# A change to a kernel

A Trainium2 kernel in raw Bass. Each change is traced through the code before it is run; then its result is given, and at the end why.

## The inputs

From the reference program:

~~~python
kernel_name = 'mk_adaln_d2_jaxref_r8_3f3a02'
~~~

The reference program's inputs, by name, type and shape:

~~~text
L0_attn_x: float32 [16, 256, 128]
L0_attn_Wq: float32 [128, 128]
L0_attn_bq: float32 [128]
L0_attn_Wk: float32 [128, 128]
L0_attn_bk: float32 [128]
L0_attn_Wv: float32 [128, 128]
L0_attn_bv: float32 [128]
L0_attn_Wo: float32 [128, 128]
L0_attn_bo: float32 [128]
L0_attn_dp_w1: float32 [128, 64]
L0_attn_dp_b1: float32 [64]
L0_attn_ln_g: float32 [64]
L0_attn_ln_b: float32 [64]
L0_attn_dp_w2: float32 [64, 1]
L0_attn_dp_b2: float32 [1]
L0_attn_g_w1: float32 [1, 16]
L0_attn_g_b1: float32 [16]
L0_attn_g_w2: float32 [16, 1]
L0_attn_g_b2: float32 [1]
L0_ffn_Wq: float32 [128, 128]
L0_ffn_bq: float32 [128]
L0_ffn_Wk: float32 [128, 128]
L0_ffn_bk: float32 [128]
L0_ffn_Wv: float32 [128, 128]
L0_ffn_bv: float32 [128]
L0_ffn_Wo: float32 [128, 128]
L0_ffn_bo: float32 [128]
L0_ffn_Wg: float32 [128, 8]
L0_ffn_bg: float32 [8]
L0_ffn_W1: float32 [8, 128, 512]
L0_ffn_b1: float32 [8, 512]
L0_ffn_W2: float32 [8, 512, 128]
L0_ffn_b2: float32 [8, 128]
L0_c: float32 [16, 128]
L0_wmod: float32 [128, 768]
L1_attn_qkv_w: float32 [384, 128]
L1_attn_qkv_b: float32 [384]
L1_attn_kn_g: float32 [8]
L1_attn_kn_b: float32 [8]
L1_attn_vn_g: float32 [8]
L1_attn_vn_b: float32 [8]
L1_attn_temperature: float32 [16, 1, 1]
L1_attn_attn_bias: float32 [16, 8, 8]
L1_attn_p1_w: float32 [128, 128]
L1_attn_p1_b: float32 [128]
L1_attn_p2_w: float32 [128, 128]
L1_attn_p2_b: float32 [128]
L1_ffn_w_router: float32 [128, 8]
L1_ffn_w1: float32 [8, 128, 512]
L1_ffn_w2: float32 [8, 512, 128]
L1_ffn_bias: float32 [1, 1, 128]
L1_c: float32 [16, 128]
L1_wmod: float32 [128, 768]
~~~

## The kernel

This version passes the check below. Parts that the changes do not touch are left out, as marked.

~~~python
from contextlib import ExitStack
import itertools
import numpy as np
import concourse.bass as bass
from concourse import mybir
F32 = mybir.dt.float32
F32R = mybir.dt.float32r
BF16 = mybir.dt.bfloat16
I32 = mybir.dt.int32
ALU = mybir.AluOpType
ACT = mybir.ActivationFunctionType
X_AXIS = mybir.AxisListType.X
B, S, C = 16, 256, 128
P = 128
QUAD = P // 4
TOK = B * S
NT = TOK // P
# ... lines 18 to 23 left out
CHUNK = 512
NCH = TOK // CHUNK
CT = CHUNK // P
BPC = CHUNK // S
# ... lines 28 to 37 left out
GT = CHUNK // HID
LG = CT
RG = LG
QR = 4
# ... lines 42 to 44 left out
IH = HEADS // 2
# ... lines 46 to 59 left out
def apart(b):
    n = b // BPC
    return [(("up", n + 2, 0, FC - 1), "pe")] if b % BPC and n + 2 < NCH else []
# ... lines 63 to 71 left out
def write_queue(n, w, h):
    return "act" if (n, w, h) == (0, 1, 0) else "sp"
def pieces_done(n, w):
    return ("proj", n, w) if n < CUT_BY_DVE else ("cut", n, w)
SIGNALS = {
# ... lines 77 to 79 left out
    "val": ("value", "pe dve"), "proj": ("project", "pe act dve"), "rest": ("cut", "pool"), "cut": ("cut", "act pool"), "write": ("write", ""),
# ... lines 81 to 83 left out
    "stack": ("stack", ""), "max": ("max", "pe dve"), "mrow": ("max", "pe act dve"),
    "exp": ("exp", "pe act"), "pv": ("pv", "pe"), "oc": ("turn", "act"), "turn": ("turn", "pe dve"),
    "bg": ("fill", ""),
# ... lines 87 to 90 left out
    "mg_t": ("gates", "pe act"), "mg_w": ("write", ""), "mg_r": ("fetch", ""),
# ... lines 92 to 95 left out
    "wraw": ("weights", ""), "wt": ("weights", "pe dve"), "wc": ("weights", "dve"), "blk": ("weights", "pool dve"),
# ... lines 97 to 111 left out
        self.pool, self.at, self.before = pool, at, ()
class Step:
    def __init__(self, name, work, after, rank, chain, urgent, opens, closes, then):
        self.name, self.rank, self.chain, self.urgent = name, rank, chain, urgent
        self.opens, self.closes, self.then = opens, closes, then
        self.parts = [(e, float(us)) for e, us in (part.split(":") for part in work.split())]
        self.after = list(after)
class Plan:
# ... lines 120 to 129 left out
    def step(self, *name, work="", after=(), rank=0.0, chain=None, urgent=0.0, opens=(),
             closes=(), then=None, **held):
        assert name not in self.steps, name
        if chain is not None and self.hurried is not None and self.hurried <= chain[0] <= self.hurried + 1:
            urgent += 8.0
        self.steps[name] = Step(name, work, after, rank, chain, urgent, opens, closes, then)
        if chain is not None:
            self.chain_left[chain] = self.chain_left.get(chain, 0) + 1
        for key, buffer in held.items():
            self.held[name, key] = buffer
        return name
# ... lines 141 to 178 left out
    def run(self):
# ... lines 180 to 208 left out
        def start(now):
            for e in list(queues):
                while e == "dma" or busy.get(e, 0.0) <= now:
                    queue = queues[e]
                    ranked = e == "pe"
                    for entry in sorted(queue, key=lambda q: (q[2].rank, q[1]) if ranked else (q[0] - q[2].urgent, q[2].rank, q[1])):
# ... lines 215 to 221 left out
                    if e != "dma":
# ... lines 223 to 226 left out
                    if e != "dma":
# ... lines 228 to 258 left out
def order_steps():
# ... lines 260 to 267 left out
    gated, last_pv = ("gv_v", NT // GT - 1), ("pv", B - 1, 5)
    for name, us in (("conds_in", 3.5), ("x_0", 5), ("cols_in", 7), ("mod_0", 7), ("weights", 8.5), ("bias", 10), ("x_1", 12), ("rows", 21),
                     ("x_2", 18)):
        p.step(name, work=f"dma:{us}")
    p.step("loads", work="sp:15")
    p.step("x_3", work="sp:.6 dma:6", after=[("stack", 1, 1)])
    p.step("pads", work="pool:5.5")
    p.step("masks", work="pool:11.5", after=[("pads",)])
    p.step("late", work="pool:4.2 dma:6", after=[("masks",), (("exp", 0, 0), "pe")])
# ... lines 277 to 285 left out
    for l in range(2):
        bank = p.buffer("bank")
        p.step("mod", l, work="pe:2.75 dve:1.15", urgent=9, after=[("silu",), ("mod_0",) if l == 0 else ("wmod1",)], rank=-9,
               opens=[(0, bank)], closes=[(1, bank)], bank=bank)
    p.step("wmod1", work="sp:.6 dma:6", after=[(("mod", 0), "pe"), ("stack", 1, 1)])
    p.step("bo", work="dve:.3", after=[("mod", 0), ("cols",)])
    def statistics(l, second, g, after, chain=None, rank=0.0, us=3.2):
# ... lines 293 to 301 left out
    for g, (t0, t1) in enumerate(FIRST):
        for b in range(t0 // TPB, t1 // TPB):
            ahead = [(("exp", b - LEAD, 0), "pe")] if b >= LEAD else [(("exp", 0, 0), "pe")] if g > 2 else [("proj", 0, 1)] if g > 1 else [("mod", 0)] if g else []
            p.step("moment", b, work="dve:.85", urgent=3 if g == 1 else -8 if g == 2 else BACK, after=[(f"x_{b * TPB // (NT // 4)}",), *ahead])
        p.step("stat", 0, 0, g, work="dve:2", urgent=4 if g == 1 else BACK, after=[("moment", b) for b in range(t0 // TPB, t1 // TPB)])
    for b in range(B):
        normalise(0, 0, b, 60 * (b - 4) + 4, pool="early")
        bank = p.buffer("bank")
        p.step("val", b, work="pe:1.2 dve:.55" if b < 4 else "pe:.75 dve:.48", urgent=6 if b < 4 else 0, after=[("ln_t", 0, 0, b), ("center",)] + ([(("proj", 0, 1), "pe")] if b < BPC else []),
               rank=60 * (b - 3) + 4,
               opens=[(0, bank)], closes=[(1, bank)], bank=bank)
    for n in range(NCH):
        for w in range(2):
            bank, tile = p.buffer("bank"), p.buffer("early")
            needs = [("ln_t", 0, 0, b) for b in range(BPC * n, BPC * n + BPC)] + [("head_cols",)] + ([("write", n - 1, w, h) for h in range(BPC)] if n else [])
            if n < CUT_BY_DVE:
                p.step("proj", n, w, work="pe:1.85 act:1.3 dve:1.9", urgent=3, after=needs, rank=60 * (BPC * n - 3) + 4,
                       opens=[(0, bank), (0, tile)], closes=[(1, bank), (2, tile)], bank=bank, tmp=tile)
            else:
                p.step("proj", n, w, work="pe:.9 act:1.15", urgent=3, after=needs, rank=60 * (BPC * n - 3) + 4,
                       opens=[(0, bank), (0, tile)], closes=[(1, bank)], bank=bank, tmp=tile)
                p.step("rest", n, w, work="pool:1.2", urgent=3, after=[("proj", n, w)], tmp=tile)
                p.step("cut", n, w, work="act:.53 pool:1.15", urgent=3, after=[("rest", n, w)], closes=[(1, tile)], tmp=tile)
            for h in range(BPC):
                p.step("write", n, w, h, work=f"{write_queue(n, w, h)}:1.5 dma:2.2", urgent=3 if n == 0 else 0, after=[pieces_done(n, w)])
    for n in range(NT // GT):
        tile = p.buffer("early")
        p.step("gv_q", n, work="act:.63", urgent=2 if n else 12, after=[("val", b) for b in range(n * GT // TPB, (n + 1) * GT // TPB)],
               opens=[(0, tile)], tmp=tile)
        p.step("gv_s", n, work="dve:3", urgent=0 if n else 8, after=[("gv_q", n)], tmp=tile)
        p.step("gv_a", n, work="pool:3.7", urgent=4 if n else 8, after=[("gv_s", n), ("rows",)], tmp=tile)
        p.step("gv_g", n, work="act:2", urgent=4 if n else 8, after=[("gv_a", n)], tmp=tile)
        p.step("gv_w", n, work="pool:1.3", urgent=4 if n else 8, after=[("gv_g", n)], tmp=tile)
        p.step("gv_d", n, work="dve:1.5", urgent=4 if n else 8, after=[("gv_w", n)], tmp=tile)
        p.step("gv_h", n, work="act:.35", urgent=4 if n else 8, after=[("gv_d", n)], tmp=tile)
        p.step("gv_r", n, work="dve:.55", urgent=4 if n else 8, after=[("gv_h", n)], closes=[(0, tile)], tmp=tile)
        p.step("gv_t", n, work="act:1.6", urgent=4 if n else 8, after=[("gv_r", n)])
        p.step("gv_v", n, work="pool:2.35", urgent=4 if n else 8, after=[("gv_t", n)])
# ... lines 340 to 346 stand in the diff
            p.step("max", b, u, work=f"pe:{.52 if u < 2 else .42} dve:1.2", urgent=8 if b == 0 else 2, after=[("stack", b, 0), ("stack", b, 1), ("masks",)] + ([(("mrow", b - 2), "pe")] if b >= 2 else []), rank=10 * (6 * b + u - ROWS_AT) + 3,
                   opens=[(0, pair)], closes=[(1, pair)], pair=pair)
        bank = p.buffer("bank")
        p.step("mrow", b, work="pe:.32 act:.32 dve:.42 sp:1.15 dma:2.2", urgent=9 if b < 2 else 6, after=[("max", b, u) for u in range(6)]
               + ([("mrow", b - 2)] if b >= 2 else []), rank=10 * (6 * b - 4), opens=[(0, bank)], closes=[(2, bank)], bank=bank)
        for h in range(2):
            sums = p.buffer("bank")
            for v in range(3 * h, 3 * h + 3):
                u, pair, probs = EXPS[v], p.buffer("pair"), p.buffer("probs")
                p.step("exp", b, u, work=f"pe:{.42 if u < 4 else .52} act:.93", after=[("mrow", b)], rank=10 * (6 * b + v),
                       opens=[(0, pair), (0, probs)], closes=[(1, pair)], pair=pair, probs=probs)
                p.step("pv", b, v, work="pe:.5", after=[("exp", b, u), ("gv_v", (TPB * b + u // 4) // GT)]
                       + ([("pv", b, v - 1)] if v % 3 else []), rank=10 * (6 * b + v + 2) + 5,
                       opens=[(0, sums)] if v % 3 == 0 else [], closes=[(0, probs)], sums=sums, probs=probs)
            tile, bank = p.buffer("turned"), p.buffer("bank")
            p.step("oc", b, h, work="act:.53", after=[("pv", b, 3 * h + 2)], opens=[(0, tile)], closes=[(0, sums)], sums=sums,
                   turned=tile)
            p.step("turn", b, h, work="pe:.5 dve:.45", after=[("oc", b, h)], rank=10 * (6 * b + 3 * h + 6) + 1, opens=[(0, bank)],
# ... lines 365 to 372 left out
        def change(now):
            for i in ids:
                p.pools[pool][i] = users
        return change
    p.step("wmod_over", after=[(("mod", 1), "pe")], then=found("probs", (11,), ((("mod", 1), "pe"),)))
    early_over = [pieces_done(NCH - 1, 1), pieces_done(NCH - 1, 0), ("gv_r", NT // GT - 1), *[("ln_t", 0, 0, b) for b in range(B)]]
    values_over = [gated, *[("gv_a", n) for n in range(NT // GT)]]
    p.step("values_over", after=values_over,
           then=found("probs", (5, 6, 7), ((gated, "pool"),)))
    p.step("more_tiles", after=values_over, then=found("tmp", (8, 9), ((gated, "pool"),)))
    p.step("tiles_over", after=[*[("turn", B - 1, h) for h in range(2)], last_pv])
    for pool, i, ids in (("probs", 2, (4, 5)), ("turned", 6, (6,)), ("turned", 7, (7,))):
        tile = p.buffer(pool, i)
        p.step("tile_over", i, after=[("tiles_over",)], then=lend(pool, i, "tmp", ids))
    for n in range(2):
        p.step("bg", n, work="sp:.5 dma:10", after=early_over)
    for n in range(2, 4):
        tiles = [p.buffer("probs", i) for i in (2 * n + 4, 2 * n + 5)]
# ... lines 391 to 397 stand in the diff
               rank=rank, chain=chain, opens=[(0, bank), (0, tile)], closes=[(1, bank)], bank=bank, tmp=tile)
        bank, tile2 = p.buffer("bank"), p.buffer("tmp")
        p.step("po_w", n, work="pe:.88 act:.92", after=[("po_t", n)], rank=rank, chain=chain, opens=[(0, bank), (0, tile2)],
               closes=[(0, tile), (1, bank)], bank=bank, src=tile, tmp=tile2)
        bank = p.buffer("bank")
        p.step("po_x", n, work="pe:.5 dve:.62", after=[("po_w", n)], rank=rank, chain=chain, opens=[(0, bank)],
               closes=[(0, tile2), (1, bank)], bank=bank, src=tile2)
        statistics(0, 1, n, [("po_x", n)], chain, rank)
    def one(kind, b, work, after, rank, chain, tile=None, closes=(), **held):
        bank = p.buffer("bank")
        if tile is not None:
            held["tmp"] = tile
        p.step(kind, b, work=work, after=after, rank=rank, chain=chain,
               opens=[(0, bank)] + ([(0, tile)] if tile is not None else []),
               closes=[(1, bank)] + [(0, t) for t in closes], bank=bank, **held)
    def mixture_attention(b, rank, chain):
        normalise(0, 1, b, rank, chain, after=[("late",)])
        kq, kv, kp, kt = (p.buffer("tmp") for _ in range(4))
# ... lines 416 to 424 left out
        one("mx_a", b, "pe:.87 dve:.4", [("mx_t", b), ("mx_v", b)] + values_over + ([last_pv] if b >= 4 else []), rank, chain,
            None, [kt, kv], src=kt, val=kv)
    def mixture_gates(n, rank, chain):
# ... lines 428 to 432 left out
        p.step("mg_w", n, work="sp:.6 dma:2.2", after=[("mg_t", n)])
        for h in range(NE // GHELD):
            p.step("mg_r", n, h, work="sp:.6 dma:5", after=[("mg_w", n), *(fills if n == 0 else [])]
                   + ([("acc", *held_before(n, h))] if (n, h) >= (0, 2) else []))
    def add_mixed(n, rank, chain):
        tile = p.buffer("tmp")
        p.step("am_s", n, work="act:1", urgent=2, after=[("acc", n, NE - 1)], rank=rank, chain=chain,
# ... lines 440 to 447 left out
    fills = [("bg", n) for n in range(4, 12)]
    MOE = 2000
    for n in range(NCH):
# ... lines 451 to 455 left out
    def spread(l, after):
        for n in range(B // 4):
# ... lines 458 to 462 left out
    for e in range(NE):
        p.step("sw", 0, e, work="act:.53 dve:.62",
               after=[("bg", 0), ("bg", 1), last_pv] + [(("exp", 12 + e // 2, u), "pe") for u in range(6)])
    for n in range(NCH):
# ... lines 467 to 470 left out
        for e in range(NE):
            at = MOE + 100 * (8 * n + e)
            hid = p.buffer("hid")
            for f in range(FC):
                bank = p.buffer("bank")
                p.step("up", n, e, f, work="pe:.75 act:.6", after=[("sx", n), ("sw", 0, e), last_pv]
                       + ([(("up", n, e, f - 1), "pe")] if f else []),
                       rank=at + f, opens=[(0, bank)] + ([(0, hid)] if f == 0 else []),
                       closes=[(1, bank)] + ([(0, split)] if (e, f) == (NE - 1, FC - 1) else []), bank=bank, hid=hid, parts=split)
            bank = p.buffer("bank")
            for f in range(FC):
                p.step("down", n, e, f, work="pe:.88", after=[("up", n, e, f)]
                       + [("bg", 2), ("bg", 3)] + ([("down", n, e, f - 1)] if f else []), rank=at + 110 + f,
                       opens=[(0, bank)] if f == 0 else [], closes=[(0, hid)] if f == FC - 1 else [], bank=bank, hid=hid)
            p.step("mix", n, e, work="dve:.7", after=[("down", n, e, FC - 1), ("mg_r", n, e // GHELD)],
                   closes=[(0, bank)], bank=bank)
            p.step("acc", n, e, work="pool:1.25", after=[("mix", n, e)] + ([("acc", n, e - 1)] if e else []))
        add_mixed(n, MOE - 300, (20 + n, -1, 0))
    p.step("w1", work="sp:.1 dma:12", after=[("sw", 0, e) for e in range(NE)])
    for e in range(NE):
        p.step("sw", 1, e, work="act:.53 dve:.62", after=[("w1",), (("up", NCH - 1, e, FC - 1), "pe")])
# ... lines 492 to 498 stand in the diff
    p.step("blk", work="pool:1.2 sp:11 dma:5 dve:.3", after=[(("proj", NCH - 1, 0), "pe"), (("proj", NCH - 1, 1), "pe"), last_pv])
    p.step("gam", work="pool:1.3", after=[last_pv])
    p.step("tab", work="pool:2", after=[last_pv])
    def linear_attention(n, rank):
        batches = range(BPC * n, BPC * n + BPC)
        tiles = {b: [p.buffer("tmp") for _ in range(7)] for b in batches}
        for b in batches:
            chain, (kq, kk, ks, _, _, _, _) = (20 + n, b, 2), tiles[b]
            normalise(1, 0, b, rank + b, chain)
            one("la_v", b, "pe:.86 dve:.65", [("ln_t", 1, 0, b), ("wc",)], rank + b, chain, kk)
            p.step("la_s", b, work="act:.53", after=[("la_v", b)], rank=rank + b, chain=chain, urgent=1, opens=[(0, ks)], src=kk, tmp=ks)
            one("la_q", b, "pe:.43 act:.4", [("ln_t", 1, 0, b), ("wc",), (("la_v", b), "pe")], rank + b, chain, kq)
        p.step("la_r", n, work="dve:3.2", after=[("la_s", b) for b in batches], rank=rank, chain=(20 + n, BPC * n, 2),
               squares=[tiles[b][2] for b in batches])
        for b in batches:
            chain, (kq, kk, ks, kb, ka, kh, ko) = (20 + n, b, 2), tiles[b]
            p.step("la_m", b, work="dve:.65", after=[("la_r", n)], rank=rank + b, chain=chain, closes=[(0, ks)], src=kk)
            if b < B - LAST:
# ... lines 517 to 525 left out
    def route(g, rank, chain):
# ... lines 527 to 535 left out
        p.step("rt_v", g, work="dve:.8", urgent=-3, after=[("rt_k", g)] + [("rt_d", b - 2) for b in batches if b >= 2], rank=rank, chain=chain)
        p.step("rt_w", g, work="dve:1.3", after=[("rt_c", g)], rank=rank, chain=chain, urgent=1, closes=[(0, slots)], slots=slots)
        for b in batches:
            one("rt_b", b, "pe:.22 act:.8", [("ln_t", 1, 1, b), ("tab",), ("rt_e", g)] + ([("rt_d", b - 2)] if b >= 2 else []), rank, chain)
            p.step("rt_d", b, work=f"pool:{5 if n < NCH - 1 else 5.9} dma:1.5", after=[("rt_b", b), ("rt_v", g), ("rt_w", g), *fills, *apart(b)], rank=rank, chain=chain)
    p.hurried = 20 + NCH - 2
    for n in range(NCH):
        pieces_first = [("ft", 1)] if n == NCH - 1 else []
# ... lines 544 to 546 left out
    for u in range(UNITS):
        e, at = ORDER[u][0], 9 * MOE + 100 * u
        here = B - BPC if u < EARLY else B
        p.step("fetch", u, work="sp:.5 dma:2.5", after=[("rt_d", b) for b in range(here)] + ([("ans", u - RINGS)] if u >= RINGS else []))
        split, bank, hid = p.buffer("parts"), p.buffer("bank"), p.buffer("hid")
        p.step("ft", u, work="pe:.4 act:.53 dve:.62", urgent=8 if u < 2 else 0, after=[("fetch", u)], rank=at - 150, opens=[(0, split), (0, bank)],
# ... lines 553 to 566 left out
        p.step("send", u, work=f"pool:{5.95 if u < RESTED else 5.1} dma:1.5", after=[("ans", u)])
    spread(1, [("acc", NCH - 1, NE - 1), ("rt_c", NCH - 1)])
    for b in range(B):
        tile = p.buffer("tmp")
        p.step("bias", b, work="dve:.75", urgent=-20, after=[("sg_m", 1, k) for k in range(B // 4)] + [("ln_z", 1, 1, b)], chain=(92, b, 0),
# ... lines 572 to 574 left out
    for n in range(NCH):
        p.step("yin", n, work="sp:.6 dma:3.5", after=[("send", u) for u in range(UNITS if n else EARLY)] + [("bias", b) for b in range(B)])
# ... lines 577 to 579 left out
        else:
            p.step("sum", n, work="dve:2.15", urgent=0 if n else -20, after=[("yin", n)])
        p.step("store", n, work="sp:.42 dma:2.5", after=[last_sum(n)])
# ... lines 583 to 592 left out
        self.eng, self.settled = eng, {}
    def wait_ge(self, sem, value):
        if value > self.settled.get(id(sem), 0):
            self.eng.wait_ge(sem, value)
            self.settled[id(sem)] = value
class Clock:
    at = None
def build(nc, a, out):
    ctx = ExitStack()
    with ctx:
        def sb(name, shape, dt=F32):
            return ctx.enter_context(nc.sbuf_tensor(name, shape, dt))
        def semaphore(name):
            return ctx.enter_context(nc.semaphore(name))
        p = order_steps()
        clock = Clock()
        stage_sems = {key: semaphore("_".join(key)) for key in p.total}
# ... lines 610 to 628 left out
        gb_tok = sb("gb_tok", [P, B, C])
        ew1 = sb("ew1", [P, NE, FF])
        ew2 = sb("ew2", [P, NE, FC, C])
        q_stack = [sb(f"q_stack{i}", [P, 4, S], F32R) for i in range(QR)]
        k_stack = [sb(f"k_stack{i}", [P, 4, S], F32R) for i in range(QR)]
# ... lines 634 to 637 left out
        before = sb("before", [P, P], BF16)
# ... lines 639 to 656 left out
        q_pieces, k_pieces = (nc.dram_tensor(name, [NCH, BPC, PIECES, HD, 2, IH, S], BF16, kind="Internal").ap()
                              for name in ("q_pieces", "k_pieces"))
        gate_rows = nc.dram_tensor("gate_rows", [NCH, NE, CHUNK], F32, kind="Internal").ap()
        routed = nc.dram_tensor("routed", [SLOTS, ROW], F32, kind="Internal").ap()
        answers = nc.dram_tensor("answers", [TOPK * TOK, C], F32, kind="Internal").ap()
        conds_in, cols_in, weights_in, late_in, bias_in, rows_in = (
            semaphore(n) for n in ("conds_in", "cols_in", "weights_in", "late_in", "bias_in", "rows_in"))
        mod_in = [semaphore(f"mod_in{i}") for i in range(2)]
        x_in = [semaphore(f"x_in{i}") for i in range(4)]
        piece_out = [[semaphore(f"piece_out{i}{h}") for h in range(BPC)] for i in range(2)]
        q_in = [semaphore(f"q_in{i}") for i in range(QR)]
        k_in = [semaphore(f"k_in{i}") for i in range(QR)]
        m_in = [semaphore(f"m_in{i}") for i in range(QR)]
        qk_in, fill_out, ew_in, ew1_in = (
            semaphore(n) for n in ("qk_in", "fill_out", "ew_in", "ew1_in"))
        ew2_in = [semaphore(f"ew2_in{i}") for i in range(4)]
        raw_in, blk_in, blk_zero, columns, gates_out = (semaphore(n) for n in ("raw_in", "blk_in", "blk_zero", "columns", "gates_out"))
        gates_in = [semaphore(f"gates_in{i}") for i in range(2)]
        routed_out = [semaphore(f"routed_out{i}") for i in range(2)]
        xb_in = [semaphore(f"xb_in{i}") for i in range(RINGS)]
        answer_out = [semaphore(f"answer_out{i}") for i in range(RINGS)]
        y_in = [semaphore(f"y_in{i}") for i in range(NCH)]
# ... lines 679 to 691 stand in the diff
        w_t = sb("w_t", [P, 5, C])
        wr = sb("wr", [P, NE])
        spare = gb_tok[:, :, :].rearrange("p b c -> p (b c)")
        wmod = ew2[:, 6:8, :, :].rearrange("p e f c -> p (e f c)")[:, 0:MOD * C]
        zeros = spare[:, 0:C]
        wqk_turned = spare[:, 2 * C:4 * C].rearrange("p (w c) -> p w c", w=2)
        AT = 4 * C
        pieces = [[spare[:, AT + k * CHUNK // 2:AT + (k + 1) * CHUNK // 2].bitcast(BF16) for k in range(3 * wh, 3 * wh + 3)]
                  for wh in range(2)]
        PLACES = ((slice(0, 3), slice(3, 6, 2), slice(4, 5)), (slice(2, 5), slice(0, 6, 5), slice(1, 2)))
        q_heads, k_heads = ([t[:, :, :].rearrange("p a t -> p (a t)").bitcast(BF16).rearrange("p (i t) -> p i t", i=IH)
                             for t in stacks] for stacks in (q_stack, k_stack))
        xd = a["L0_attn_x"].rearrange("b (t p) c -> p (b t) c", p=P)
        XT = NT // len(x_in)
        COLS, n_cols = {}, 0
        for name, n in (("L0_c", B), ("L1_c", B),
                        ("L0_attn_bq", 1), ("L0_attn_bk", 1), ("L0_attn_bo", 1), ("L0_ffn_bq", 1),
                        ("L0_ffn_bk", 1), ("L0_ffn_bo", 1), ("L0_ffn_bv", 1), ("L1_attn_p1_b", 1), ("L1_attn_p2_b", 1),
# ... lines 710 to 714 left out
        CONDS = 2 * B
# ... lines 716 to 735 left out
        cT = cols[:, 0:2 * B].rearrange("p (l b) -> p l b", l=2)
        sil = sb("sil", [P, 2, B])
        modT = sb("modT", [P, 2, MOD, B])
        sgn = sb("sgn", [P, 2, B])
        mag = sb("mag", [P, 2, B])
# ... lines 741 to 759 left out
        small = sb("small", [P, 2, MOD, B])
# ... lines 761 to 830 left out
        def _(eng):
# ... lines 832 to 841 left out
            for l in range(2):
                eng.dma_start(cond_rows[l * B:(l + 1) * B, :], a[f"L{l}_c"]).then_inc(conds_in, 16)
# ... lines 844 to 852 left out
                load_row(name, bias_in)
            load_x(1)
            load_x(2)
            for name in ROWS:
                if name not in EARLY_ROWS:
                    load_row(name, rows_in)
            def last_x():
                load_x(3)
            def wmod1():
                w.wait_ge(*done("mod", 0, by="pe"))
                eng.dma_start(wmod, a["L1_wmod"]).then_inc(mod_in[1], 16)
            def write(n, wh, h):
                dst = (q_pieces, k_pieces)[wh]
                w.wait_ge(*done(*pieces_done(n, wh)))
                for piece, places in enumerate(PLACES[wh]):
                    to_rows = dst[n, h, places, :, :, :, :].rearrange("s d j i t -> (d j i) s t")
                    eng.dma_start(to_rows, pieces[wh][piece][:, h * S:(h + 1) * S].unsqueeze(1).to_broadcast(
                        list(to_rows.shape))).then_inc(piece_out[wh][h], 16)
# ... lines 871 to 877 stand in the diff
                w.wait_ge(piece_out[wh][b % BPC], 16 * 3 * (n + 1))
                for j in range(2):
                    eng.dma_start(dst[r][HALF * j:HALF * j + DEEP, :, :].rearrange("p i t -> p (i t)"),
                                  src[n, b % BPC, :, :, j, :, :].rearrange("s d i t -> (s d) (i t)")).then_inc(sem_in[r], 16)
            def mrow(b):
                r = b % QR
                w.wait_ge(*done("mrow", b))
                for part in range(2):
                    eng.dma_start(q_heads[r][DEEP + part:P:HALF, :, :],
                                  m_pieces[:, b % 2, part, :]).then_inc(m_in[r], 16)
            def bg(n):
                if n < 2:
                    for wh in range(2):
                        w.wait_ge(*done(*pieces_done(NCH - 1, wh)))
                    w.wait_ge(*done("gv_r", NT // GT - 1))
                    for b in range(B):
                        w.wait_ge(*done("ln_t", 0, 0, b, by="pe"))
                    eng.dma_start(ew1[:, 4 * n:4 * n + 4, :],
                                  a["L0_ffn_W1"][4 * n:4 * n + 4].rearrange("e p f -> p e f")).then_inc(ew_in, 16)
                elif n < 4:
                    e = 4 * (n - 2)
                    for c in cleared("first", "bg", n) + cleared("second", "bg", n):
# ... lines 900 to 911 left out
            def wraw():
# ... lines 913 to 927 left out
            def mg_r(n, h):
# ... lines 929 to 931 left out
                else:
                    for wh in range(2):
                        for half in range(BPC):
                            w.wait_ge(piece_out[wh][half], 16 * 3 * NCH)
# ... lines 936 to 942 left out
            def w2(h):
                es = slice(2 * h, 2 * h + 2)
                w.wait_ge(*done("down", NCH - 1, 2 * h + 1, FC - 1))
                eng.dma_start(ew2[:, es, :, :], a["L1_ffn_w2"][es, :, :].rearrange("e (k p) c -> p e k c", p=P)).then_inc(
                    ew2_in[h], 16)
            def fetch(u):
                k = u % RINGS
                e, half = ORDER[u]
                for r in range(2):
                    w.wait_ge(routed_out[r], 16 * TPB * TOPK * ((B - BPC if u < EARLY else B) // 2))
# ... lines 953 to 955 left out
            def yin(n):
                for k in range(RINGS):
                    w.wait_ge(answer_out[k], 16 * CT * (UNITS if n else EARLY) // RINGS)
                for b in range(B):
# ... lines 960 to 966 left out
            mine = {"x_3": last_x, "wmod1": wmod1, "write": write, "stack": stack, "mrow": mrow, "bg": bg, "wraw": wraw, "blk": blk,
                    "mg_w": mg_w, "mg_r": mg_r, "w1": w1, "w2": w2, "fetch": fetch, "yin": yin, "store": store}
            for step in p.orders["sp"]:
                clock.at = step, "sp"
                if step[0] in mine:
                    mine[step[0]](*step[1:])
            w.wait_ge(result_out, 16 * NCH)
            w.wait_ge(fill_out, 16 * 8)
            for wh in range(2):
                for h in range(BPC):
                    w.wait_ge(piece_out[wh][h], 16 * 3 * NCH)
            for r in range(2):
                w.wait_ge(routed_out[r], 16 * TPB * TOPK * B // 2)
# ... lines 980 to 982 left out
        def _(eng):
# ... lines 984 to 1003 left out
            def mod(l):
# ... lines 1005 to 1009 left out
                for g in range(MOD):
                    last = eng.matmul(psum[:, i, g * B:(g + 1) * B], wmod[:, g * C:(g + 1) * C], sil[:, l, :],
# ... lines 1012 to 1047 left out
            def max_(b, u):
                r, s = b % QR, held("pair", "max", b, u)
# ... lines 1050 to 1052 left out
                w.wait_ge(q_in[r], 32 * (b // QR + 1))
                w.wait_ge(k_in[r], 32 * (b // QR + 1))
# ... lines 1055 to 1057 left out
                for n, i in enumerate(ii):
                    for j in range(2):
                        of = slice(HALF * j, HALF * j + DEEP)
                        last = eng.matmul(psum[:, 2 * s + j, n * width:(n + 1) * width],
                                          q_heads[r][of, i, qb * P:(qb + 1) * P], k_heads[r][of, i, 0:width],
                                          start=False, stop=True, skip_group_check=True)
                last.then_inc(sem("max", "pe"))
            def mrow(b):
                i = held("bank", "mrow", b)
                for u in range(6):
                    w.wait_ge(*done("max", b, u))
                for c in cleared("bank", "mrow", b):
# ... lines 1070 to 1073 left out
                last.then_inc(sem("mrow", "pe"))
            def exp(b, u):
                r, s = b % QR, held("pair", "exp", b, u)
                kb, ii = exp_heads(u)
                width = P * (2 - kb)
                w.wait_ge(m_in[r], 16 * 2 * (b // QR + 1))
# ... lines 1080 to 1082 left out
                for n, i in enumerate(ii):
                    for j in range(2):
                        of = slice(HALF * j, HALF * j + DEEP + 2)
                        last = eng.matmul(psum[:, 2 * s + j, n * width:(n + 1) * width],
                                          k_heads[r][of, i, kb * P:(kb + 1) * P], q_heads[r][of, i, kb * P:S],
# ... lines 1088 to 1317 left out
            def la_o(b):
                i, kk = held("bank", "la_o", b), held("src", "la_o", b)
                t2 = T(kk)[:, :].rearrange("p (t n) -> p t n", n=2 * C)
                w.wait_ge(*done("la_h" if b >= B - LAST else "la_g", b))
# ... lines 1322 to 1363 left out
            def rt_c(g):
# ... lines 1365 to 1380 left out
                if g == NCH - 1:
# ... lines 1382 to 1393 left out
                i, k = held("bank", "ft", u), u % RINGS
                w.wait_ge(xb_in[k], 16 * (u // RINGS + 1))
                for c in cleared("bank", "ft", u):
                    w.wait_ge(*c)
                for m in range(CT):
                    last = eng.transpose(psum[:, i, m * P:(m + 1) * P], xb[:, k, m, 0:C], ident[:, :])
                last.then_inc(sem("ft", "pe"))
            mine = {"conds": conds, "cols": cols_, "head_cols": head_cols, "mod": mod, "ln_t": ln_t, "val": val, "proj": proj, "max": max_, "mrow": mrow,
                    "exp": exp, "pv": pv, "turn": turn, "po_t": po_t, "po_w": po_w, "po_x": po_x, "am_x": am_x,
                    "mx_k": mx_k, "mx_v": mx_v, "mx_s": mx_s, "mx_t": mx_t, "mx_a": mx_a, "vo_t": vo_t, "vo": vo, "mg_l": mg_l,
                    "mg_t": mg_t, "up": up, "down": down, "sg_m": sg_m, "wt": wt, "la_q": la_q,
                    "la_v": la_v, "la_o": la_o, "la_a": la_a, "la_1": la_1, "la_2": la_2, "la_x": la_x, "rt_s": rt_s,
                    "rt_c": rt_c, "rt_b": rt_b, "ft": ft, "up2": up2, "down2": down2, "keep": keep, "sum_p": sum_p}
            for step in p.orders["pe"]:
                clock.at = step, "pe"
                if step[0] in mine:
                    mine[step[0]](*step[1:])
        @block.vector
# ... lines 1412 to 1418 stand in the diff
                eng.scalar_tensor_tensor(y.bitcast(I32), v.bitcast(I32), -0.5, magic[:, :].to_broadcast(list(v.shape)),
                                         ALU.mult, ALU.add).then_inc(chain.sem, chain.more())
                w.wait_ge(chain.sem, chain.n)
                eng.scalar_tensor_tensor(t, y, 1.0, y, ALU.mult, ALU.mult).then_inc(chain.sem, chain.more())
                w.wait_ge(chain.sem, chain.n)
                eng.tensor_tensor(t, t, v, ALU.mult).then_inc(chain.sem, chain.more())
                w.wait_ge(chain.sem, chain.n)
                eng.scalar_tensor_tensor(t, t, -10.0 / 3.0, t, ALU.add, ALU.mult).then_inc(chain.sem, chain.more())
                w.wait_ge(chain.sem, chain.n)
                eng.scalar_tensor_tensor(y, t, 5.0, y, ALU.add, ALU.mult).then_inc(chain.sem, chain.more())
                w.wait_ge(chain.sem, chain.n)
                eng.scalar_tensor_tensor(t, y, -0.5 * 0.375 ** 3, y, ALU.mult, ALU.mult).then_inc(chain.sem, chain.more())
                w.wait_ge(chain.sem, chain.n)
                eng.tensor_tensor(t, t, v, ALU.mult).then_inc(chain.sem, chain.more())
# ... lines 1433 to 1438 stand in the diff
                w.wait_ge(weights_in, 16 * 4)
                w.wait_ge(qk_in, 16 * 2)
                for wh in range(2):
                    eng.tensor_copy(wqk_turned[:, wh, :].rearrange("p (d j i) -> p d j i", j=2, d=HD),
                                    wqk[:, wh, :].rearrange("p (i j d) -> p d j i", j=2, d=HD))
                eng.tensor_copy(qk_rows[:, 1, :].rearrange("p (d j i) -> p d j i", j=2, d=HD),
                                qk_rows[:, 0, :].rearrange("p (i j d) -> p d j i", j=2, d=HD)).then_inc(sem("head_rows"), 1)
            def center():
                w.wait_ge(weights_in, 16 * 4)
                w.wait_ge(bias_in, 16 * len(EARLY_ROWS))
                for k, t in enumerate((wvd[:, C:VW], bias_vd[:, C:VW])):
                    eng.tensor_reduce(means[:, k:k + 1], t, X_AXIS, ALU.add).then_inc(chain.sem, chain.more())
                w.wait_ge(chain.sem, chain.n)
                eng.tensor_scalar(means[:, :], means[:, :], 1.0 / HID, None, ALU.mult).then_inc(chain.sem, chain.more())
                w.wait_ge(chain.sem, chain.n)
                for k, t in enumerate((wvd[:, C:VW], bias_vd[:, C:VW])):
                    last = eng.tensor_scalar(t, t, means[:, k:k + 1], None, ALU.subtract)
                last.then_inc(sem("center"), 1)
# ... lines 1457 to 1459 left out
            def mod(l):
                scales, gates_ = modT[:, l, 1:MOD:3, :], modT[:, l, 2:MOD:3, :]
                w.wait_ge(*done("mod", l, by="pe"))
                eng.tensor_copy(modT[:, l, :, :], psum[:, held("bank", "mod", l), 0:MOD * B].rearrange(
                    "p (g b) -> p g b", b=B)).then_inc(chain.sem, chain.more())
# ... lines 1465 to 1566 left out
            def max_(b, u):
# ... lines 1568 to 1570 left out
                if b >= 2:
                    w.wait_ge(*done("mrow", b - 2, by="pe"))
# ... lines 1573 to 1575 left out
            def mrow(b):
                m = psum[0:HEADS, held("bank", "mrow", b), 0:S]
                w.wait_ge(*done("mrow", b, by="act"))
                if b >= 2:
                    w.wait_ge(m_in[(b - 2) % QR], 16 * 2 * ((b - 2) // QR + 1))
                eng.tensor_tensor(m_pieces[:, b % 2, 1, :], m, m_pieces[:, b % 2, 0, :], ALU.subtract).then_inc(sem("mrow"), 1)
# ... lines 1582 to 1634 left out
            def mx_a(b):
# ... lines 1636 to 1640 left out
                if b >= 4:
                    w.wait_ge(*done("pv", B - 1, 5))
# ... lines 1643 to 1793 left out
            def rt_v(g):
# ... lines 1795 to 1797 left out
                w.wait_ge(*done("pv", B - 1, 5))
# ... lines 1799 to 1809 left out
            def rt_w(g):
# ... lines 1811 to 1816 left out
                if g < NCH - 1:
# ... lines 1818 to 1874 left out
            def sum_p(n):
                ts = slice(CT * n, CT * (n + 1))
                w.wait_ge(*done("sum_p", n, by="pe"))
                for k in range(B // 4):
# ... lines 1879 to 1883 left out
            def sum_(n):
# ... lines 1885 to 1887 left out
                for k in range(B // 4):
# ... lines 1889 to 1898 left out
            mine = {"head_rows": head_rows, "head_cols": head_cols, "mod": mod, "moment": moment, "stat": stat, "ln_z": ln_z, "val": val, "proj": proj, "center": center, "gv_s": gv_s,
                    "gv_d": gv_d, "gv_r": gv_r, "max": max_, "mrow": mrow, "turn": turn, "bo": bo,
# ... lines 1901 to 1910 left out
        def _(eng):
# ... lines 1912 to 1935 left out
            def write(n, wh, h):
# ... lines 1937 to 1975 left out
            def gv_g(n):
                t = T(held("tmp", "gv_g", n))[:, :]
                w.wait_ge(*done("gv_a", n))
                eng.activation(t, t, ACT.Gelu).then_inc(sem("gv_g"), 1)
            def gv_h(n):
                t = T(held("tmp", "gv_h", n))[:, 0:GT * GW]
                w.wait_ge(*done("gv_d", n))
                eng.activation(t, t, ACT.Gelu).then_inc(sem("gv_h"), 1)
# ... lines 1984 to 1987 left out
            def exp(b, u):
# ... lines 1989 to 1992 left out
                eng.activation(pair_of_tiles(held("probs", "exp", b, u)), psum[:, 2 * s:2 * s + 2, :], ACT.Exp,
                               scale=float(HD) ** -0.5).then_inc(sem("exp"), 1)
            def mrow(b):
                w.wait_ge(*done("mrow", b, by="pe"))
                if b >= 2:
                    w.wait_ge(m_in[(b - 2) % QR], 16 * 2 * ((b - 2) // QR + 1))
                eng.copy(m_pieces[:, b % 2, 0, :],
                         psum[0:HEADS, held("bank", "mrow", b), 0:S]).then_inc(sem("mrow", "act"), 1)
# ... lines 2001 to 2029 left out
            def mx_e(b):
# ... lines 2031 to 2034 left out
                for n in range(TPB):
                    last = eng.activation(T(kp)[:, n * S:(n + 1) * S], psum[:, i, n * S:(n + 1) * S], ACT.Exp,
# ... lines 2037 to 2048 left out
            def mg_e(g):
                t = gates[:, g * LG:(g + 1) * LG, :]
                w.wait_ge(*done("mg_l", g))
                eng.activation(t, t, ACT.Exp).then_inc(sem("mg_e"), 1)
# ... lines 2053 to 2066 left out
            def sw(l, e):
# ... lines 2068 to 2071 left out
                else:
                    w.wait_ge(ew1_in, 16)
                    w.wait_ge(*done("up", NCH - 1, e, FC - 1, by="pe"))
# ... lines 2075 to 2082 left out
            def up(n, e, f):
                w.wait_ge(*done("up", n, e, f, by="pe"))
                w.wait_ge(*done("pv", B - 1, 5))
# ... lines 2086 to 2101 left out
            def sg_m(l, n):
                w.wait_ge(*done("sg_m", l, n, by="pe"))
                w.wait_ge(*done("acc", NCH - 1, NE - 1))
                eng.copy(gb_tok[:, 4 * n:4 * n + 4, :].rearrange("p b c -> p (b c)"),
                         bank(held("bank", "sg_m", l, n))).then_inc(sem("sg_m"), 1)
            def la_q(b):
                w.wait_ge(*done("la_q", b, by="pe"))
                for c in cleared("tmp", "la_q", b):
                    w.wait_ge(*c)
                eng.activation(T(held("tmp", "la_q", b))[:, 0:S], psum[:, held("bank", "la_q", b), 0:S], ACT.Identity,
                               bias=col("L1_attn_qkv_b")).then_inc(sem("la_q"), 1)
            def la_s(b):
                w.wait_ge(*done("la_v", b))
                for c in cleared("tmp", "la_s", b):
                    w.wait_ge(*c)
                eng.activation(T(held("tmp", "la_s", b))[:, :], T(held("src", "la_s", b))[:, :],
                               ACT.Square).then_inc(sem("la_s"), 1)
            def la_1(b):
                w.wait_ge(*done("la_1", b, by="pe"))
                for c in cleared("tmp", "la_1", b):
# ... lines 2122 to 2127 stand in the diff
                eng.activation(t, t, ACT.Identity, bias=small[:, 1, 0, b:b + 1],
                               scale=modT[:, 1, 2, b:b + 1]).then_inc(sem("la_c"), 1)
            def rt_e(g):
# ... lines 2131 to 2136 stand in the diff
                w.wait_ge(*done("pv", B - 1, 5))
                w.wait_ge(*done("tab"))
                if b >= 2:
                    w.wait_ge(routed_out[r], 16 * TPB * TOPK * (b // 2))
                eng.copy(rows_buf[:, r, :, :, C], dest[:, :, TPB * b:TPB * (b + 1)].rearrange("p k t -> p t k"))
                eng.copy(rows_buf[:, r, :, :, 0:C], psum[:, held("bank", "rt_b", b), 0:S].rearrange(
                    "p (t c) -> p t c", c=C).unsqueeze(2).to_broadcast([P, TPB, TOPK, C])).then_inc(sem("rt_b"), 1)
            def ft(u):
                k = held("parts", "ft", u)
                w.wait_ge(*done("ft", u, by="pe"))
                for c in cleared("parts", "ft", u):
                    w.wait_ge(*c)
                eng.copy(parts[2 * k][:, :], bank(held("bank", "ft", u))).then_inc(sem("ft", "act"), 1)
            mine = {"conds": conds, "cols": cols_, "mrow": mrow, "silu": silu, "ln_a": ln_a, "ln_t": ln_t, "proj": proj, "cut": cut, "write": write, "gv_q": gv_q, "gv_g": gv_g, "gv_h": gv_h, "gv_t": gv_t, "exp": exp,
                    "oc": oc, "po_t": po_t, "po_w": po_w, "mx_k": mx_k, "mx_e": mx_e, "mx_t": mx_t, "vo_t": vo_t,
                    "mg_e": mg_e, "mg_t": mg_t, "am_s": am_s, "sw": sw, "sx": sx, "up": up, "up2": up2, "sg_m": sg_m,
                    "sg_r": sg_r, "la_q": la_q, "la_s": la_s, "la_1": la_1, "la_c": la_c, "rt_e": rt_e, "rt_b": rt_b, "ft": ft}
            for step in p.orders["act"]:
# ... lines 2155 to 2158 left out
        def _(eng):
            w = Waits(eng)
            chain = Tally(semaphore("gpsimd_chain"))
# ... lines 2162 to 2179 left out
            def masks():
# ... lines 2181 to 2184 left out
                stages = (
                    lambda h: (select(rows_qk[h, 0, :], [[-1, P]], 1, 0, 1.0, ALU.not_equal),
                               select(rows_qk[h, 1, :], [[-1, P]], 1, HALF, 1.0, ALU.not_equal),
                               select(rows_kq[h, 0, :], [[-1, P]], 1, 0, 1.0, ALU.not_equal),
                               select(rows_kq[h, 1, :], [[-1, P]], 1, HALF, 1.0, ALU.not_equal),
                               select(mask_qk[h, :, :], [[0, 4], [-1, HALF]], 1, 0, MASKED, ALU.is_ge),
                               select(mask_kq[h, :, :], [[0, 4], [1, HALF]], -1, 0, MASKED, ALU.is_ge)),
                    lambda h: (select(rows_qk[h, :, :], [[0, 2], [0, P]], -1, HALF - 2, 0.0, ALU.is_ge),
                               select(rows_kq[h, :, :], [[0, 2], [0, P]], 1, -1, 0.0, ALU.is_ge),
                               select(mask_qk[h, :, :], [[0, 4], [0, HALF]], -1, HALF - 2, MASKED, ALU.is_ge),
                               select(mask_kq[h, :, :], [[0, 4], [0, HALF]], 1, -1, MASKED, ALU.is_ge)),
                    lambda h: (select(rows_qk[h, 1, :], [[1, P]], -P, P * (HALF - 1) - HALF, 1.0, ALU.is_ge),
                               select(rows_kq[h, 0, :], [[-1, P]], P, HALF - 1, 1.0, ALU.is_ge)))
                for stage in stages:
                    w.wait_ge(chain.sem, chain.n)
                    for j in range(2):
                        last = stage(slice(HALF * j, HALF * (j + 1)))[-1]
                    if stage is not stages[-1]:
# ... lines 2203 to 2208 stand in the diff
                    eng.dma_start(fw[:, i, :], a[f"L0_ffn_W{n}"]).then_inc(late_in, 16)
                eng.dma_start(wg[:, :], a["L0_ffn_Wg"]).then_inc(late_in, 16)
                eng.dma_start(wr[:, :], a["L1_ffn_w_router"]).then_inc(late_in, 16)
            def ln_p(b):
                k = held("tmp", "ln_p", b)
                w.wait_ge(*done("stat", 0, 0, first_group(b)))
                for c in cleared("tmp", "ln_p", b):
                    w.wait_ge(*c)
                for n in range(TPB):
                    t = TPB * b + n
                    last = eng.tensor_scalar(T(k)[:, n * C:(n + 1) * C], x[:, t, :], mv[:, t, 0:1], rstd[:, t:t + 1],
                                             ALU.subtract, ALU.mult)
                last.then_inc(sem("ln_p"), 1)
            def rest(n, wh):
                t = T(held("tmp", "rest", n, wh))[:, :]
                w.wait_ge(*done("proj", n, wh, by="act"))
                eng.tensor_tensor(t, t, pieces[wh][0], ALU.subtract).then_inc(sem("rest"), 1)
            def cut(n, wh):
# ... lines 2227 to 2265 left out
            def blk():
                t3 = temp_blk.rearrange("p (h d) -> p h d", d=HD)
                for wh in range(2):
                    w.wait_ge(*done("proj", NCH - 1, wh, by="pe"))
# ... lines 2270 to 2282 left out
            def tab():
# ... lines 2284 to 2292 left out
                eng.iota(slot_i[:, :, :].rearrange("p k (n t) -> p k n t", t=CT), pattern=[[CT, TOPK], [P * TOPK * CT, NCH], [1, CT]],
# ... lines 2294 to 2305 left out
            def rt_d(b):
# ... lines 2307 to 2320 left out
                if b // BPC == NCH - 1:
# ... lines 2322 to 2348 left out
def kernel(**inputs):
# ... lines 2350 to 2357 left out
    out = nc.dram_tensor("out", (B, S, C), F32, kind="ExternalOutput").ap()
# ... lines 2359 to 2361 left out
~~~

## The check

Each version is built for the chip and then run in the instruction-level simulator with its race detector on. The run must end, and the outputs must be finite and agree with the reference within bounds. A version can fail by a data race, a semaphore race, a deadlock, NaN or inf, wrong values, a read of memory that it has not written, or a refusal by the build. The simulator fills memory that was never written with NaN and refuses most reads of bytes that still belong to an earlier tile. The race detector takes semaphore waits and drains, with what follows from them, as order. Queue order serves between TensorE's matmuls and transposes, except in the row-tile case below; on another engine it does not order a compute instruction's write after an earlier compute instruction's read, whatever the distance. It also counts as data races, when nothing orders them, two engines on one PSUM bank and 32-partition quadrant, reads included; two matmuls from different row tiles of one tiling mode into one bank and quadrant; and two Pool instructions in which different Q7 cores both read or both write the same 16 partitions, the cores being counted from each operand's start partition. A wait on an engine's compute instruction covers its earlier compute instructions. Most reads of SBUF or PSUM bytes last written under another tensor's name are refused, padding included.

## Change 1, to the kernel above

~~~diff
--- before.py
+++ after.py
@@ -340,7 +340,7 @@
     ROWS_AT = 9
     for b in range(B):
         for w in range(2):
-            p.step("stack", b, w, work="sp:1.4 dma:2.0", urgent=3 if b < 2 else 0, after=[("write", b // BPC, w, b % BPC)]
+            p.step("stack", b, w, work="sp:1.4 dma:2.0", urgent=9 if b < 1 else 3 if b < 2 else 0, after=[("write", b // BPC, w, b % BPC)]
                    + ([(("exp", b - QR, u), "pe") for u in range(6)] if b >= QR else []))
         for u in range(6):
             pair = p.buffer("pair")
@@ -391,7 +391,7 @@
         p.step("free", n, work="sp:0", after=[("values_over",)], opens=[(0, t) for t in tiles])
         p.step("bg", n, work="sp:.8 dma:10", after=[("free", n)], first=tiles[0], second=tiles[1])
     for n in range(4, 12):
-        p.step("bg", n, work="sp:.8 dma:9", after=[("mrow", B - 1)])
+        p.step("bg", n, work="sp:.8 dma:9", after=[("mrow", B - 1), ("wraw",)])
     def project_out(n, rank, chain):
         bank, tile = p.buffer("bank"), p.buffer("tmp")
         p.step("po_t", n, work="pe:.45 act:.48", after=[("turn", b, h) for b in range(BPC * n, BPC * n + BPC) for h in range(2)] + [("late",), ("bo",)],
@@ -492,7 +492,7 @@
     for h in range(4):
         p.step("w2", h, work="sp:.5 dma:4", after=[(("down", NCH - 1, 2 * h + 1, FC - 1), "pe")]
                + ([("fetch", u) for u in range(2)] if h == 3 else []))
-    p.step("wraw", work="sp:10 dma:6", after=[*values_over, ("mrow", B - 1)])
+    p.step("wraw", work="sp:1.5 dma:6", urgent=20, after=[*values_over, ("mrow", B - 1)])
     for g in range(5):
         one("wt", g, "pe:.12 dve:.22", [("wraw",)], MOE - 60, (91, g, 0))
     p.step("wc", work="dve:2.5", after=[("wt", g) for g in range(5)] + [("mod", 1)])
@@ -679,13 +679,14 @@
         result_out = semaphore("result_out")
         consts = semaphore("consts")
         IDENT, COUNTERS, ZEROS, VA_PAD, VA_ONES, EMPTY, MASKS = range(1, 8)
-        minus = semaphore("minus")
+        minus, minus_later = semaphore("minus"), semaphore("minus_later")
         wqk = sb("wqk", [P, 2, C])
         wvd = sb("wvd", [P, VW])
         means = sb("means", [P, 2])
         magic = sb("magic", [P, 1])
         mixed_bias = sb("mixed_bias", [P, 1])
         least = sb("least", [P, 1])
+        ready = sb("ready", [P, 2])
         wo = sb("wo", [P, C])
         fw = sb("fw", [P, 4, C])
         wg = sb("wg", [P, NE])
@@ -871,7 +872,7 @@
             def stack(b, wh):
                 r, n = b % QR, b * S // CHUNK
                 dst, src, sem_in = ((q_heads, q_pieces, q_in), (k_heads, k_pieces, k_in))[wh]
-                w.wait_ge(minus, 1)
+                w.wait_ge(*((minus, 1) if r < BPC else (minus_later, 1)))
                 if b >= QR:
                     for u in range(6):
                         w.wait_ge(*done("exp", b - QR, u, by="pe"))
@@ -1412,7 +1413,7 @@
         def _(eng):
             w = Waits(eng)
             chain = Tally(semaphore("vector_chain"))
-            for r in range(QR):
+            for r in range(BPC):
                 last = eng.memset(k_heads[r][:, :, :], -1.0)
             last.then_inc(minus, 1)
             def rsqrt(y, v, t):
@@ -1433,6 +1434,7 @@
                 w.wait_ge(chain.sem, chain.n)
                 return eng.scalar_tensor_tensor(y, t, 1.5 * 0.375, y, ALU.add, ALU.mult)
             eng.memset(least[:, :], EPS)
+            eng.memset(ready[:, :], 0.0)
             eng.memset(magic[:, :], float(0x5F3759DF)).then_inc(chain.sem, chain.more())
             w.wait_ge(chain.sem, chain.n)
             def head_rows():
@@ -2122,6 +2124,8 @@
                     w.wait_ge(*c)
                 eng.activation(T(held("tmp", "la_1", b))[:, 0:S], psum[:, held("bank", "la_1", b), 0:S], ACT.Gelu,
                                bias=col("L1_attn_p1_b")).then_inc(sem("la_1"), 1)
+                if b % BPC == BPC - 1 and b < B - 1:
+                    eng.activation(ready[:, 1:2], ready[:, 0:1], ACT.Exp)
             def la_c(b):
                 t = T(held("src", "la_c", b))[:, 0:S]
                 w.wait_ge(*done("la_2", b))
@@ -2131,6 +2135,8 @@
                 t = sc[:, g * RG:(g + 1) * RG, :]
                 w.wait_ge(*done("rt_s", g))
                 eng.activation(t, t, ACT.Exp).then_inc(sem("rt_e"), 1)
+                if g < NCH - 2:
+                    eng.activation(ready[:, 1:2], ready[:, 0:1], ACT.Gelu)
             def rt_b(b):
                 r = b % 2
                 w.wait_ge(*done("rt_b", b, by="pe"))
@@ -2203,6 +2209,9 @@
                         last.then_inc(chain.sem, chain.more())
                 last.then_inc(consts, 1)
                 w.wait_ge(consts, MASKS)
+                for r in range(BPC, QR):
+                    last = eng.memset(k_heads[r][:, :, :], -1.0)
+                last.then_inc(minus_later, 1)
             def late():
                 eng.dma_start(wo[:, :], a["L0_attn_Wo"]).then_inc(late_in, 16)
                 for i, n in enumerate("qkvo"):
~~~

### Trace

Step 1. Hunks in order.
- - `stack`: planned urgency for b = 0 goes from 3 to 9.
- `bg` 4..11: plan dependency `("wraw",)` added.
- `wraw`: planned SP time 10 to 1.5, urgency 20.
- New semaphore `minus_later`; new SBUF tensor `ready` [P, 2] F32, 8 bytes of data per partition.
- SP `stack`: waits `minus` for r < BPC, else `minus_later`.
- DVE prologue: memsets `k_heads[0..1]` instead of `[0..3]`.
- DVE: memset of `ready` to 0, no increment.
- ACT `la_1`: for odd b below B - 1, an extra Exp from `ready[:, 0:1]` to `ready[:, 1:2]`.
- ACT `rt_e`: for g < NCH - 2, an extra Gelu on the same columns.
- Pool `masks`: memsets `k_heads[2..3]`, increments `minus_later`.

Step 2. Does every k_heads slot still get its -1 rows before use? BPC = 512/256 = 2, QR = 4. DVE loop `range(BPC)` covers r = 0, 1; Pool loop `range(BPC, QR)` covers 2, 3. Together they cover four slots, each once. SP at b = 0, 1 waits `minus` >= 1; at b = 2, 3 waits `minus_later` >= 1; at b = 4, 5 r is 0, 1 again; at b = 15, r = 3. The `Waits` cache is keyed by `id(sem)`, so the two semaphores do not mask each other, and the skipped repeats are on values already met.

Step 3. Is the -1 memory ordered against PE? `exp` reads rows `of = slice(HALF * j, HALF * j + DEEP + 2)`, two rows more than the stack DMA writes. For b = 2 the path is Pool memset of slots 2 and 3, `minus_later` on the last one (covering the earlier), SP wait, then the DMA with `.then_inc(sem_in[r], 16)`. PE waits `k_in[r], 32 * (b // QR + 1)` in `max_` before it reads, and `exp` follows through `mrow`. The memset is thus ahead of both the DMA that writes the same slot and PE's reads. Ordered.

Step 4. Is the Pool memset legal, and do its cores clash? The target is SBUF, a bf16 view of an F32R tensor; memset is a Pool operation per the Trainium skill's GPSIMD Engine Reference, which bars Pool from PSUM. Both memsets start at partition 0 and span all partitions, so the cores own the same partitions in each, and the two targets are different tensors. The preceding selects write masks and row tables, not k_stack, and `w.wait_ge(consts, MASKS)` stands between them and the memsets. No Pool clash appears.

Step 5. Can SP stall for ever on `minus_later`? The plan does not name masks as a prerequisite of `stack` at b = 2. Planned `masks` is after `("pads",)` only, 5.5 us, so it becomes ready at about 5.5 us when Pool has just come free. `stack(2, w)` is planned after `write(1, w, 0)`, after `proj(1, w)`, which needs ln_t of batches 2 and 3. Pool work ahead of masks would have to depend on SP work behind stack(2). `max` 0 itself requires masks, and gv_a and rest come later in ready time; ln_p needs only statistics. `late` is after masks and cannot precede it. Inside masks, `w.wait_ge(consts, MASKS)` was there before the added lines and counts increments that do not depend on SP's stacks as far as printed. The Pool prologue that raises `consts` is partly left out. No cycle follows from the printed lines.

Step 6. Does the higher urgency of stack 0 break anything? It stays after `write(0, w, 0)`, and the code waits `piece_out[w][0] >= 16*3*1` = 48. `write(0, 1, 0)` is issued by ACT, the other on SP; SP's own write must be listed first because the plan has it as a prerequisite. ACT's write waits on `pieces_done(0, 1)`, produced by proj, which needs no stack. SP waiting a little earlier cannot block it. The q and k counts per slot remain 32 per round.

Step 7. wraw ahead of the fills: cycle or overwrite? Its planned prerequisites are `values_over` and `mrow(B - 1)`. values_over rests on `gv_v` of the last group and all `gv_a`, neither after bg 4..11. `mrow(B-1)` likewise. Fills are consumed by `mg_r(0, h)` and `rt_d`, both downstream of wraw now, and neither is a prerequisite of it. The plan graph stays acyclic. The body of wraw (lines 913 to 927) and the fill branch of bg (900 to 911) are left out, so their actual waits and wraw's destination cannot be checked. Its planned prerequisites are unchanged, and the end count `fill_out, 16 * 8` still matches eight fills, n = 4..11.

Step 8. Who writes `ready` before ACT reads it? DVE memsets both columns, then the magic memset increments chain. ACT first touches `ready` after `la_1(1)`. By then ACT has waited on many later DVE increments, for example `gv_h` on `done("gv_d", n)`, and a wait covers the engine's earlier instructions. So both columns are written and the DVE write is ordered before ACT's write of column 1. Exp of 0 is 1 and Gelu of 0 is 0: finite, and no line shown reads column 1.

Step 9. Do the ACT instructions on `ready` race among themselves? Column 0 is read only; column 1 is written only. No write follows a read of the same bytes, which is a case queue order does not cover. What is left is write after write on column 1. From la_1(1) to rt_e(0): la_c(1) follows the extra Exp in the ACT queue and increments, the chain reaches PE's rt_s(0), and rt_e(0) waits on `done("rt_s", g)`. That pair is ordered by semaphores. From rt_e(0)'s Gelu to la_1(3)'s Exp a return path is not printed; the two could be near neighbours. The Trainium skill's ScalarE queue is strict FIFO (PSUM — Partial Sum Buffer), and both are same-size writes of the same column by one engine, with no reader. The check's stated exclusion is for writes after reads. A residual doubt stays here.

Step 10. Do the extra activations harm neighbours? They carry no increment, so `done` totals for la_1 and rt_e are unchanged; the real activation increments first. Operands are [P, 1] fp32 in SBUF, legal for ACT. The Trainium skill says a pass places a table load before an activation needing another set (ScalarE: Activation LUTs), so function switching alters time, not values. The next rt_e(1) and la_1 calls keep their own waits.

Step 11. Space and semaphore number: growth is a few bytes per partition and one semaphore; the totals are left out and cannot be formed.

Step 12. Weighing. The riskiest new access is PE's read of the -1 rows in slots 2 and 3, closed by `w.wait_ge(*((minus, 1) if r < BPC else (minus_later, 1)))` followed by the `k_in` count. The remaining doubts are the repeated unread write of `ready[:, 1:2]` and the unseen wraw body, a possible race at most. Nothing certain was found; the forecast is that it passes.

Verdict before the run: it passes the check (chance of passing: 82 in 100).

### Result

The version passed the check. It also gave the right result on a Trainium2 chip.

## Why change 1 passed

A near version produced NaN or inf:

~~~text
NonfiniteError: dt.float32@ready_set:[[1, 128], [1, 1]]_acted has 128 nonfinite elements, 100%
~~~

From that version to this one:

~~~diff
--- before.py
+++ after.py
@@ -687,5 +687,5 @@
         mixed_bias = sb("mixed_bias", [P, 1])
         least = sb("least", [P, 1])
-        ready = sb("ready", [P, 1])
+        ready = sb("ready", [P, 2])
         wo = sb("wo", [P, C])
         fw = sb("fw", [P, 4, C])
@@ -2126,5 +2126,5 @@
                                bias=col("L1_attn_p1_b")).then_inc(sem("la_1"), 1)
                 if b % BPC == BPC - 1 and b < B - 1:
-                    eng.activation(ready[:, :], ready[:, :], ACT.Exp)
+                    eng.activation(ready[:, 1:2], ready[:, 0:1], ACT.Exp)
             def la_c(b):
                 t = T(held("src", "la_c", b))[:, 0:S]
@@ -2137,5 +2137,5 @@
                 eng.activation(t, t, ACT.Exp).then_inc(sem("rt_e"), 1)
                 if g < NCH - 2:
-                    eng.activation(ready[:, :], ready[:, :], ACT.Gelu)
+                    eng.activation(ready[:, 1:2], ready[:, 0:1], ACT.Gelu)
             def rt_b(b):
                 r = b % 2
~~~

The two dummy activations come back again and again, so the easiest break is feeding one's result into the next. `eng.memset(ready[:, :], 0.0)` fills both columns, and each activation reads `ready[:, 0:1]` and writes `ready[:, 1:2]`. The input therefore stays 0 and each result is `Exp` of 0 = 1 or `Gelu` of 0 = 0.

The near version used one column in place. `if b % BPC == BPC - 1 and b < B - 1` gives seven `Exp`, at b = 1, 3, ... 13; `if g < NCH - 2` gives six `Gelu`. Worked by hand, alternating: 1, 0.84, 2.3, 2.3, about 10, about 10, about 2e4, and the fifth `Exp` exceeds fp32. Without any `Gelu` between, the values are 1, 2.7, 15, about 4e6, and again overflow at the fifth. The exact interleaving is not printed. The message names `ready_set:[[1, 128], [1, 1]]_acted`, all 128 elements, which fits the [P, 1] tensor. The deciding rule comes from the message: a nonfinite activation result on the way fails the check, even in a scratch tensor that no printed line uses for an output.

The moved -1 fill holds by `minus_later`, which SP awaits before the DMA of slots 2 and 3; PE then awaits `k_in`.

The trace in hindsight. The forecast was right. Step 8 decided it: "Exp of 0 is 1 and Gelu of 0 is 0: finite", with column 0 never rewritten. It did not spell out the growth that in-place use would cause.

Step 5 is false in "ln_p needs only statistics": the code also runs `for c in cleared("tmp", "ln_p", b)`, so `ln_p` waits for its tile too. The no-deadlock result stands. That step's order of later Pool work rested on the left-out planner, and step 7 on the left-out bodies of `wraw` and `bg`.

The pass settles, for the check, step 9's doubt about repeated writes of `ready[:, 1:2]`, step 5's masks order and step 11's space.

To carry over. When a dummy activation is added to warm a table and is issued repeatedly, follow its scratch value through every repetition: input and output in separate columns keep it fixed, while in-place `Exp` overflows within a few calls and fails a check for nonfinite values.
